# A change to a kernel

A Trainium2 kernel in Tile. Each change is traced through the code before it is run; then its result is given, and at the end why.

## The inputs

The reference program's inputs, by name, type and shape:

~~~text
x: float32 [16, 256, 256]
ctx_1024: float32 [16, 120, 256]
g_xattn: float32 [1]
g_ffn: float32 [1]
L0_xattn_pe: float32 [512, 64]
L0_xattn_W_in: float32 [256, 256]
L0_xattn_b_in: float32 [256]
L0_xattn_g_ln: float32 [256]
L0_xattn_beta_ln: float32 [256]
L0_xattn_Wp1: float32 [64, 320]
L0_xattn_bp1: float32 [320]
L0_xattn_Wp2: float32 [320, 256]
L0_xattn_bp2: float32 [256]
L0_xattn_a: float32 [1]
L0_xattn_g1: float32 [256]
L0_xattn_be1: float32 [256]
L0_xattn_W1a: float32 [256, 512]
L0_xattn_b1a: float32 [512]
L0_xattn_W1b: float32 [512, 256]
L0_xattn_b1b: float32 [256]
L0_xattn_g2: float32 [256]
L0_xattn_be2: float32 [256]
L0_xattn_W2a: float32 [256, 512]
L0_xattn_b2a: float32 [512]
L0_xattn_W2b: float32 [512, 256]
L0_xattn_b2b: float32 [256]
L0_ffn_Wm: float32 [256, 256]
L0_ffn_bm: float32 [256]
L0_ffn_expert_emb: float32 [32, 16]
L0_ffn_W1: float32 [16, 32, 128]
L0_ffn_b1: float32 [16, 128]
L0_ffn_W2: float32 [16, 128, 32]
L0_ffn_b2: float32 [16, 32]
L0_ffn_Wo: float32 [256, 256]
L0_ffn_bo: float32 [256]
~~~

## The kernel

This version passes the check below. Parts that the changes do not touch are left out, as marked.

~~~python
from contextlib import ExitStack
from functools import partial
from itertools import chain
import concourse.bass as bass
import concourse.tile as tile
from concourse import mybir
from concourse.masks import make_identity
from concourse._compat import with_exitstack
FP = mybir.dt.float32
FR = mybir.dt.float32r
I32 = mybir.dt.int32
AF = mybir.ActivationFunctionType
ALU = mybir.AluOpType
AX = mybir.AxisListType
PSUM = bass.MemoryType.PSUM
DRAM = bass.MemoryType.DRAM
P = 128
B, L, D = 16, 256, 256
S = 120
SH = S // 2
SQ = SH // 2
LF = 512
DPOS = 64
DP1 = DPOS + D
DFF = 2 * D
NM = DFF // P
H, HD, E, I = 8, 32, 16, 128
NT = B * L // P
NB = 8
TB = 512
EPS = 1e-5
PW = 320
CH = 8
NK = P // CH
KST = 3 * HD + 2
GE = 2
AHEAD = 2
COPIES = 4
LOG2E = 1.4426950408889634
MAGIC = 1.5 * 2**23 + 127
EXP2 = (-0.00132646, 0.00967162, -0.05550735, 0.2402224, -0.69314698)
NH = 3
WIN = L + SQ
N1 = 4
FINISH = 8 * 3 * D
ROUTE = 12 * TB + 6 * TB
MLP = 24 * TB + 12 * NM * D
IDLE = 2 * TB
PARTS = 1, 1, 1
HALVES = ("turn", "first", "turn", "first"), ("conv", "second", "conv", "second")
PREPARE = 20
LAG = 2
LOAD = E + 2
LASTS = 20, 20
SWITCH = 16, 16
COLS, at = {}, 0
# ... lines 57 to 62 left out
NCOL = at
ROWS_Z = {n: i * D for i, n in enumerate(("b_in", "g_ln", "beta_ln"))}
ROWS = {n: i * D for i, n in enumerate(("b1b", "b2b", "bo"))}
NROW = 3 * D
# ... lines 67 to 70 left out
):
    nc = tc.nc
    dram = ctx.enter_context(tc.tile_pool(name="dram", bufs=1, space=DRAM))
    base = ctx.enter_context(tc.tile_pool(name="base", bufs=1))
    const = ctx.enter_context(tc.tile_pool(name="const", bufs=1))
    small = ctx.enter_context(tc.tile_pool(name="small", bufs=2))
    x_tiles = x.rearrange("(t p) d -> p t d", p=P)
    out_tiles = out.rearrange("(t p) d -> p t d", p=P)
    cv = const.tile([P, NCOL], FP, name="cv")
    ident = const.tile([P, P], FP, name="ident")
    rev = const.tile([P, E], FP, name="rev")
    Y = const.tile([P, NT, D], FP, name="Y")
    mv1 = const.tile([P, NT, 2], FP, name="mv1")
    mv2 = const.tile([P, NT, 2], FP, name="mv2")
    mv3 = const.tile([P, NT, 2], FP, name="mv3")
    def col(name, i=0, n=P):
        c = COLS[name] + i
        return cv[0:n, c : c + 1]
    def scalar(name, func):
        t = const.tile([P, 1], FP, name=f"s_{name}")
        nc.scalar.activation(t, col(name), func)
        return t
    def split(hi, lo, src, scale, eng=None):
        eng = eng or nc.vector
        eng.tensor_scalar(hi, src, scale, None, ALU.mult)
        nc.vector.scalar_tensor_tensor(lo, src, scale, hi.bitcast(FP), ALU.mult, ALU.subtract)
    def rsqrt_eps(*args, **kwargs):
        gen = rsqrt_some(*args, **kwargs)
        try:
            while True:
                next(gen)
        except StopIteration as e:
            return e.value
    def rsqrt_some(name, v, n, parts=P, twice=False, pool=small, bufs=2):
        m = 2 * n if twice else n
        ve, r, t = (
            pool.tile([P, m], FP, name=f"{name}_{k}", tag=f"{name}_{k}", bufs=bufs)[0:parts]
            for k in ("ve", "r", "t")
        )
        nc.vector.tensor_scalar(ve[:, 0:n], v, EPS, None, ALU.add)
        if twice:
            nc.vector.tensor_scalar(ve[:, n:], v, 1 + EPS, EPS * EPS, ALU.mult, ALU.add)
        nc.vector.tensor_scalar(
            t.bitcast(I32), ve.bitcast(I32), 1, None, ALU.arith_shift_right
        )
        nc.vector.tensor_scalar(
            r.bitcast(I32), t.bitcast(I32), -1.0, float(0x5F3759DF), ALU.mult, ALU.add
        )
        for _ in range(3):
            yield
            nc.vector.scalar_tensor_tensor(t, r, -0.5, r, ALU.mult, ALU.mult)
            nc.vector.tensor_tensor(t, t, ve, ALU.mult)
            nc.vector.scalar_tensor_tensor(r, t, 1.5, r, ALU.add, ALU.mult)
        return r
    def stats(mv, i, src, parts=P):
        st = small.tile([P, 6], FP, name="bn", tag="bn", bufs=4)[0:parts]
        nc.vector.bn_stats(st, src)
        nc.vector.bn_aggr(mv[0:parts, i, :], st)
    def offset(mean, r, n):
        off = small.tile([P, n], FP, name="off", tag=f"off{n}", bufs=4)
        nc.vector.scalar_tensor_tensor(off, mean, -1.0, r, ALU.mult, ALU.mult)
        return off
    def normed(dst, src, mv, t0, r, off=None):
        mean = mv[:, t0 : t0 + 4, 0]
        for j in range(4):
            c = slice(j, j + 1)
            if off is not None:
                nc.scalar.activation(
                    dst[:, j, :], src[:, j, :], AF.Identity, bias=off[:, c], scale=r[:, c]
                )
            else:
                nc.vector.tensor_scalar(
                    dst[:, j, :], src[:, j, :], mean[:, c], r[:, c], ALU.subtract, ALU.mult
                )
    def parted(dst, src, row, n):
        for j in range(0, 4, 4 // n):
            k = slice(j, j + 4 // n)
            nc.gpsimd.tensor_tensor(
                dst[:, k, :], src[:, k, :], row.unsqueeze(1).to_broadcast([P, 4 // n, D]), ALU.add
            )
    def three(out, pairs):
        n = len(pairs)
        for i, ((l_hi, l_lo), (r_hi, r_lo)) in enumerate(pairs):
            for j, (l, r) in enumerate(((l_hi, r_hi), (l_hi, r_lo), (l_lo, r_hi))):
                nc.tensor.matmul(
                    out=out, lhsT=l, rhs=r, start=(i == 0 and j == 0),
                    stop=(i == n - 1 and j == 2),
                )
    def shift_through(ps, w, be, b, dst):
        for m in range(NM):
            for k in range(2):
                nc.tensor.matmul(
                    out=ps[:, m : m + 1], lhsT=w[:, k, bass.ts(m, P)], rhs=col(be, k),
                    start=(k == 0), stop=(k == 1),
                )
            yield
        c = COLS[b]
        nc.vector.tensor_tensor(dst, ps[:, 0:NM], cv[:, c : c + NM], ALU.add)
    def pair(pool, name, shape, bufs=1):
        return tuple(
            pool.tile(shape, FR, name=f"{name}_{k}", tag=f"{name}_{k}", bufs=bufs)
            for k in ("hi", "lo")
        )
    def turn(job, bank, place=None):
        job.nt = place or pair(base, "nt", [P, 2, TB])
        for k in range(2):
            ps = bank("turn")
            for j in range(4):
                nc.tensor.transpose(ps[:, bass.ts(j, P)], job.n[:, j, bass.ts(k, P)], ident)
            hi, lo = (t[:, k] for t in job.nt)
            nc.scalar.copy(hi, ps)
            nc.vector.tensor_tensor(lo, ps, hi.bitcast(FP), ALU.subtract)
            yield 4 * P
    def project(ps, job, w, m):
        hi, lo = job.nt
        c = bass.ts(m, P)
        three(ps, [((w[0][:, k, c], w[1][:, k, c]), (hi[:, k], lo[:, k])) for k in range(2)])
    behind = {}
    def first(job, bank, w, b, bh, by_table):
        job.s = []
        for m in range(NM):
            ps = bank("first")
            project(ps, job, w, m)
            if job.room:
                hi, lo, f = job.room(m)
            else:
                hi, lo = pair(s_in[0], "s", [P, TB], s_in[1])
                f = base.tile([P, TB], FP, name="silu", tag="silu", bufs=2)
            job.s.append((hi, lo))
            if by_table:
                nc.scalar.activation(hi, ps, AF.Silu, bias=b[:, m : m + 1])
                behind["act"] = nc.scalar.activation(f, ps, AF.Silu, bias=b[:, m : m + 1])
            else:
                nc.scalar.activation(f, ps, AF.Tanh, bias=bh[:, m : m + 1], scale=0.5)
                nc.vector.tensor_scalar(f, f, 0.5, 0.5, ALU.mult, ALU.add)
                nc.vector.scalar_tensor_tensor(f, ps, b[:, m : m + 1], f, ALU.add, ALU.mult)
                nc.vector.tensor_copy(hi, f)
            eng = nc.vector if by_table and m >= NM // 2 else nc.gpsimd
            ins = eng.tensor_tensor(lo, f, hi.bitcast(FP), ALU.subtract)
            if eng is nc.gpsimd:
                behind["pool"] = ins
            yield 6 * TB
    def second(job, bank, v, done, wide, bias=None):
        s = job.s
        def part(ps, j2, j, k, halves, whole):
            c = bass.ts(2 * j2 + j, P)
            for i, (l, r) in halves:
                nc.tensor.matmul(
                    out=ps[:, j, :], lhsT=s[k][l][:, c], rhs=v[r][:, k],
                    start=(k == 0 and i == 0 and not (whole and (j or bias))),
                    stop=(k == NM - 1 and i == 2 and not (whole and not j)),
                )
        halves = tuple(enumerate(((0, 0), (0, 1), (1, 0))))
        def two():
            return bank("second").rearrange("p (j d) -> p j d", j=2)
        if wide:
            both = [two(), two()]
            if bias:
                for ps in both:
                    nc.tensor.matmul(
                        out=ps, lhsT=bias[0], rhs=bias[1].unsqueeze(1).to_broadcast([2 * HD, 2, D]),
                        start=True, stop=False,
                    )
            for k in range(NM):
                for h in (halves[:2], halves[2:]):
                    for j in range(4):
                        part(both[j // 2], j // 2, j % 2, k, h, True)
                if k < NM - 1:
                    yield
            for j2 in range(2):
                done(j2, both[j2])
            yield
            return
        for j2 in range(2):
            ps = two()
            for j in range(2):
                for k in range(NM):
                    part(ps, j2, j, k, halves, False)
                if j == 0:
                    yield 3 * NM * D
            done(j2, ps)
            yield 3 * NM * D
    class Mlp2:
        def __init__(self, i, room=None):
            self.i, self.room = i, room
        def norms(self):
            t0 = 4 * self.i
            for j in range(4):
                stats(mv2, t0 + j, Y[:, t0 + j, :])
            self.r = rsqrt_eps("r2", mv2[:, t0 : t0 + 4, 1], 4)
        def load(self):
            t0 = 4 * self.i
            self.x = base.tile([P, 4, D], FP, name="xr", tag="xr")
            nc.sync.dma_start(self.x, x_tiles[:, t0 : t0 + 4, :])
        def prep(self):
            t0 = 4 * self.i
            self.n = base.tile([P, 4, D], FP, name="n", tag="n")
            normed(self.n, Y[:, t0 : t0 + 4, :], mv2, t0, self.r)
        def stream(self):
            t0 = 4 * self.i
            nc.vector.scalar_tensor_tensor(
                self.x, Y[:, t0 : t0 + 4, :], tgx, self.x, ALU.mult, ALU.add
            )
            parted(self.x, self.x, tb2b, PARTS[0])
        def first(self, bank):
            return first(self, bank, w2, b2f, b2h, self.i < 2)
        def second(self, bank):
            t0 = 4 * self.i
            def done(j2, ps):
                y = Y[:, t0 + 2 * j2 : t0 + 2 * j2 + 2, :]
                nc.vector.scalar_tensor_tensor(
                    y, ps, tgx, self.x[:, 2 * j2 : 2 * j2 + 2, :], ALU.mult, ALU.add
                )
                for j in (t0 + 2 * j2, t0 + 2 * j2 + 1):
                    stats(mv3, j, Y[:, j, :])
            return second(self, bank, v2, done, self.i < 2)
# ... lines 287 to 301 left out
    NG = 4 * H
    grp = [P, NG, E]
    g_d = {}
    class Route:
        def __init__(self, i):
            self.i = i
        def norms(self):
            t0 = 4 * self.i
            self.r = rsqrt_eps("r3", mv3[:, t0 : t0 + 4, 1], 4)
        def prep(self):
            t0 = 4 * self.i
            y = Y[:, t0 : t0 + 4, :]
            self.n = base.tile([P, 4, D], FP, name="n", tag="n")
            normed(self.n, y, mv3, t0, self.r)
        def shift(self):
            y = Y[:, 4 * self.i : 4 * self.i + 4, :]
            parted(y, y, tbo, PARTS[2])
        def first(self, bank):
            self.t = pair(route, "t", [P, 2, TB])
            self.td = dram.tile([2, 2, P, TB], FP, name="t_d", tag="t_d", bufs=2)
            for q in range(2):
                hi, lo = (t[:, q] for t in self.t)
                ps = bank("first")
                project(ps, self, wm, q)
                nc.scalar.activation(hi, ps, AF.Identity, bias=col("bm", q))
                nc.vector.scalar_tensor_tensor(
                    lo, ps, col("bm", q), hi.bitcast(FP), ALU.add, ALU.subtract
                )
                for k, t in enumerate((hi, lo)):
                    nc.sync.dma_start(self.td[q, k], t.bitcast(FP))
                yield 6 * TB
        def second(self, bank):
            ps = bank("second")
            pairs = [((bd[0][:, q], bd[1][:, q]), tuple(t[:, q] for t in self.t)) for q in range(2)]
            three(ps, pairs)
            yield from self.choose(ps)
        def choose(self, ps):
            lg = route.tile([P, TB], FP, name="gt", tag="gt")
            nc.vector.transpose(lg, ps)
            lg = lg.rearrange("p (g e) -> p g e", e=E)
            def t3(name):
                return route.tile(grp, FP, name=name, tag=name)
            def t2(name):
                return small.tile([P, NG], FP, name=name, tag=name, bufs=1)
            def wide(t):
                return t.unsqueeze(2).to_broadcast(grp)
# ... lines 348 to 354 left out
            if self.i:
                yield from exp(d, ex, c, one)
            else:
                nc.scalar.activation(ex, d, AF.Exp)
            yield
# ... lines 360 to 384 left out
            gt = route.tile([P, TB], FP, name="gt", tag="gt")
            nc.vector.transpose(gt, self.ex.rearrange("p g e -> p (g e)"))
            yield
            gd = dram.tile([H, COPIES, E, TB], FP, name="g_d", tag="g_d", bufs=2)
            for k in range(COPIES):
                nc.sync.dma_start(gd[:, k], gt)
            g_d[self.i] = gd
    def some(gen, n=1):
        for _ in range(n):
            next(gen, None)
    def fetch_gates(n, t):
        per = 2 * E // GE
        i, q, e = n // per, n % per // (E // GE), n % (E // GE) * GE
        src = bass.AP(
            tensor=g_d[i].tensor, offset=g_d[i].offset + (4 * q * COPIES * E + e) * TB,
            ap=[[E * TB, 4 * COPIES], [0, HD // COPIES], [1, GE * TB]],
        )
        nc.sync.dma_start(t.rearrange("p e t -> p (e t)"), src)
    def load_stacks(i, td):
        for q in range(2):
            t = stacks[(2 * i + q) % 3]
            for part, k in enumerate((0, 1, 0)):
                nc.sync.dma_start(
                    t[bass.ts(part, HD)].bitcast(FP), td[q, k].rearrange("(h r) t -> r h t", r=HD)
                )
    with ExitStack() as ph:
        banks = {
            name: ph.enter_context(tc.tile_pool(name=f"b_{name}", bufs=2, space=PSUM))
            for name in ("turn", "first", "second", "conv")
        }
        def bank(name):
            return banks[name].tile([P, TB], FP, name=f"b_{name}", tag=f"b_{name}")
        early = ph.enter_context(tc.tile_pool(name="early", bufs=2, side="right"))
        s_in = early, NM + 2
        cst = ph.enter_context(ExitStack())
        conv_p = cst.enter_context(tc.tile_pool(name="conv_p", bufs=1, side="right"))
        front_st = ph.enter_context(ExitStack())
        front = front_st.enter_context(tc.tile_pool(name="front", bufs=1))
        zn = conv_p.tile([P, P // 2, 2, 3 * B], FP, name="zn")
        w1 = tuple(early.tile([P, 2, DFF], FR, name=f"w1_{k}", bufs=1) for k in ("hi", "lo"))
        v1 = tuple(early.tile([P, NM, D], FR, name=f"v1_{k}", bufs=1) for k in ("hi", "lo"))
        filt_d = dram.tile([D, 2 * PW], FP, name="filt_d")
        xs, hankel = {}, {}
        bc = front.tile([P, NROW], FP, name="bc", bufs=1)
        def row(name):
            return bc[:, ROWS[name] : ROWS[name] + D]
        def load_x(i):
            xs[i] = early.tile([P, 4, D], FP, name="xb", tag="xb", bufs=3)
            queue = nc.gpsimd if 2 <= i <= N1 else nc.sync
            queue.dma_start(xs[i], x_tiles[:, 4 * i : 4 * i + 4, :])
        def hank_tile():
            return conv_p.tile([P, CH * WIN], FP, name="hk", tag="hk", bufs=NH)
        def load_hankel(n):
            t = hank_tile().rearrange("p (c w) -> p c w", c=CH)
            for g in range(2):
                for par in range(2):
                    src = bass.AP(
                        tensor=filt_d.tensor,
                        offset=filt_d.offset + (g * P + n * CH) * 2 * PW + par * PW,
                        ap=[[1, SQ], [2 * PW, CH], [1, WIN]],
                    )
                    o = g * P // 2 + par * SQ
                    nc.sync.dma_start(t[o : o + SQ], src)
            hankel[n] = t
        def staged(src, k, n, queue):
            t = early.tile([P, 4 * D], FP, name="stage", tag="stage", bufs=2)
            t = t.rearrange("p (k n) -> p k n", n=n)[:, 0:k]
            queue.dma_start(t, src)
            return t
# ... lines 454 to 458 left out
        wp2 = f2[:, LF + DP1 : LF + DP1 + 3 * D].rearrange("p (m d) -> p m d", m=3)
        nc.sync.dma_start(cv, cols)
        nc.sync.dma_start(pe_sb, pe_t)
        nc.sync.dma_start(wp1, Wp1)
        nc.sync.dma_start(wp2[:, 0:2, :], Wp2[0 : 2 * P, :].rearrange("(c p) n -> p c n", p=P))
        nc.sync.dma_start(wp2[0:DPOS, 2, :], Wp2[2 * P : DP1, :])
        w_in = front.tile([P, 2, D], FP, name="w_in")
        nc.scalar.dma_start(w_in, W_in.rearrange("(c p) n -> p c n", p=P))
# ... lines 467 to 473 left out
        def load_ctx(g):
            nc.scalar.dma_start(ctx_sb[g], ctx_r[:, :, bass.ts(g, 4 * P)])
        load_ctx(0)
        b_in = front.tile([P, D], FP, name="b_in")
        nc.gpsimd.memset(b_in, 0.0)
        nc.scalar.dma_start(b_in[0:1], rows_z[0:D].unsqueeze(0))
        gz = front.tile([P, 2, P], FP, name="gz")
# ... lines 481 to 501 left out
        ones = front.tile([P, 8 * TB // P], FR, name="ones")
        nc.gpsimd.memset(ones.bitcast(FP), 1.0)
        nc.scalar.copy(ones, ones.bitcast(FP))
        unit = dram.tile([P, 8 * TB // P], FP, name="unit")
        nc.scalar.dma_start(unit, ones.bitcast(FP))
        pick = early.tile([2 * HD, P], FR, name="pick", bufs=1)
# ... lines 508 to 512 left out
        def two_parts(t, src):
            nc.vector.tensor_copy(t, src[0 : 2 * HD])
            nc.vector.tensor_tensor(t[low], src[low], t[low].bitcast(FP), ALU.subtract)
        one_row = front.tile([P, P // 2], FP, name="one_row")
        nc.gpsimd.memset(one_row, 0.0)
        nc.gpsimd.memset(one_row[0:1], 1.0)
        both = front.tile([P, P], FP, name="both")
# ... lines 520 to 525 left out
        for w in (w_in[:, 0], w_in[:, 1], b_in[0:1]):
            n = w.shape[0]
            mean = front.tile([P, 1], FP, name="w_mean", tag="w_mean", bufs=3)[0:n]
# ... lines 529 to 531 left out
        b1_in = early.tile([2 * HD, D], FR, name="b1_in", bufs=1)
        two_parts(b1_in, row("b1b"))
        nc.gpsimd.memset(zn[:, :, :, B : 2 * B], 0.0)
        filt = front.tile([P, 2, 2, PW], FP, name="filt")
# ... lines 536 to 539 left out
        nea = const.tile([P, 1], FP, name="nea")
# ... lines 541 to 568 left out
        class Context:
            def __init__(self, half):
                self.half = half
            def product(self):
                self.ss = front.tile([P, 16], FP, name="ss", tag="ss", bufs=2)
                for t in range(4):
# ... lines 575 to 591 left out
                    sq = front.tile([P, 4, P], FP, name="sq", tag="sq")
# ... lines 593 to 598 left out
            def norm(self):
                var = bank("turn")[:, 0:16]
                nc.tensor.matmul(out=var, lhsT=both, rhs=self.ss, start=True, stop=True)
                rz = rsqrt_eps("rz", var, 16, pool=front)
                for j in range(16):
                    b, k = 8 * self.half + j // 2, j % 2
                    nc.vector.scalar_tensor_tensor(
                        zn[:, :, k, b : b + 2 * B + 1 : 2 * B],
                        z_sb[:, 4 * self.half + j // 4, j % 4].rearrange("p (r e) -> p r e", e=2),
                        rz[:, j : j + 1], gz[:, 1].rearrange("p (r e) -> p r e", e=2),
                        ALU.mult, ALU.add,
                    )
# ... lines 611 to 613 left out
        def roots(first, last):
            for _ in some_roots(first, last):
                pass
        def some_roots(first, last):
            n, t = 4 * (last - first), slice(4 * first, 4 * last)
            r = yield from rsqrt_some(f"r1{first}", mv1[:, t, 1], n, twice=True, pool=early, bufs=1)
            both = [(r[:, k : k + n], offset(mv1[:, t, 0], r[:, k : k + n], n)) for k in (n, 0)]
            for i in range(first, last):
                c = bass.ts(i - first, 4)
                root[i] = [(r[:, c], off[:, c]) for r, off in both]
        def early_roots():
            for first, last in ((2, N1), (N1, NB)):
                for i in range(first, last):
                    t = conv_p.tile([P, 4, D], FP, name="xt", tag="xt", bufs=2)
                    nc.gpsimd.dma_start(t, x_tiles[:, 4 * i : 4 * i + 4, :])
                    for j in range(4):
                        stats(mv1, 4 * i + j, t[:, j, :])
                        if j % 2:
                            yield
                yield from some_roots(first, last)
                yield
        class Mlp1:
            room = None
            def __init__(self, i):
                self.i = i
            def norms(self):
                i = self.i
                if i + 1 < NB and i + 1 not in xs:
                    load_x(i + 1)
                self.x = xb = xs.pop(i)
                if i < 2:
                    for j in range(4):
                        stats(mv1, 4 * i + j, xb[:, j, :])
                    roots(i, i + 1)
            def prep(self):
                i, t0, xb = self.i, 4 * self.i, self.x
                (r_n, off_n), (r_x, off_x) = root[i]
                self.n = early.tile([P, 4, D], FP, name="n1", tag="n1")
                normed(self.n, xb, mv1, t0, r_n, off_n if i > N1 else None)
                normed(xb, xb, mv1, t0, r_x, off_x)
            def first(self, bank):
                return first(self, bank, w1, b1f, None, True)
            def second(self, bank):
                def done(j2, ps):
                    nonlocal done_b
                    xb = self.x[:, 2 * j2 : 2 * j2 + 2, :]
                    t = 4 * self.i + 2 * j2
                    y = Y[:, t : t + 2, :]
                    d = done_k * CH
                    def part(t, c):
                        return t.rearrange("p j (g d) -> p j g d", g=2)[:, :, :, c]
                    was, to_be = slice(0, d), slice(d, P)
                    if d:
                        x_c, y_c = part(xb, was), part(y, was)
                        nc.vector.tensor_tensor(x_c, part(ps, was), x_c, ALU.add)
                        nc.gpsimd.tensor_tensor(y_c, x_c, y_c, ALU.mult)
                    if d < P:
                        nc.vector.tensor_tensor(
                            part(y, to_be), part(ps, to_be), part(xb, to_be), ALU.add
                        )
                    done_b += 1
                return second(self, bank, v1, done, True, (pick, b1_in))
        y4 = Y.rearrange("p (b h) (g d) -> p h b g d", h=2, g=2)
        turned = {}
        def conv_mm(n):
            hk = hankel.pop(n)
            outs = [bank("conv") for g in range(2)]
            t = conv_p.tile([P, 2, L], FP, name="cvs", tag="cvs", bufs=2)
# ... lines 682 to 715 left out
        def conv():
            for k in range(NK):
                conv_mm(k)
                if k:
                    conv_turn(k - 1)
                yield
            conv_turn(NK - 1)
            yield
        b1f, b2f, b2h = (const.tile([P, NM], FP, name=n) for n in ("b1f", "b2f", "b2h"))
        def folded(t, g, be, b, w, f):
            for _ in shift_through(bank("first"), t, be, b, f):
                yield
            for k in range(2):
                split(w[0][:, k], w[1][:, k], t[:, k], col(g, k))
# ... lines 730 to 737 left out
        for _ in turn(m0, bank):
# ... lines 739 to 742 left out
        for _ in m0.first(bank):
            pass
        tb2b = const.tile([P, D], FP, name="tb2b")
        nc.vector.tensor_scalar(tb2b, row("b2b"), tgx, None, ALU.mult)
        tbo = const.tile([P, D], FP, name="tbo")
        nc.vector.tensor_scalar(tbo, row("bo"), tgf, None, ALU.mult)
        front_st.close()
        late = ctx.enter_context(tc.tile_pool(name="late", bufs=1))
        w2 = pair(late, "w2", [P, 2, DFF])
        v2 = pair(late, "v2", [P, NM, D])
        def halves(parts, src):
            with tc.issue_after(behind["act"].ins):
                nc.scalar.copy(parts[0], src)
            with tc.issue_after(behind["pool"].ins):
                nc.gpsimd.tensor_tensor(parts[1], src, parts[0].bitcast(FP), ALU.subtract)
        def early_weights():
            t = staged(W2a.rearrange("(c p) n -> p c n", p=P), 2, DFF, nc.gpsimd)
            yield from folded(t, "g2", "be2", "b2a", w2, b2f)
            nc.vector.tensor_scalar(b2h, b2f, 0.5, None, ALU.mult)
            yield
            t = staged(W2b.rearrange("(c p) n -> p c n", p=P), NM, D, nc.gpsimd)
            halves(v2, t)
            yield
        def units(t):
            nc.sync.dma_start(
                t[3 * HD : KST].rearrange("p h t -> p (h t)").bitcast(FP),
                unit.rearrange("(r p) c -> r (p c)", r=2),
            )
        def late_weights():
            def parts(dst, src):
                nc.scalar.copy(dst[0], src)
                nc.gpsimd.tensor_tensor(dst[1], src, dst[0].bitcast(FP), ALU.subtract)
            t_wm = staged(Wm.rearrange("(c p) n -> p c n", p=P), 2, D, nc.sync)
            t = early.tile([P, 4 * D], FP, name="stage", tag="stage", bufs=2)
            t = t.rearrange("p (q c) -> p q c", c=P)[:, 0:2]
            nc.gpsimd.memset(t, 0.0)
            for q in range(2):
                for g in range(4):
                    nc.sync.dma_start(t[bass.ts(g, HD), q, bass.ts(4 * q + g, E)], emb)
            yield
            parts(wm, t_wm)
            parts(bd, t)
            yield
            ts = []
            for q in range(2):
                ee = slice(8 * q, 8 * q + 8)
                t = early.tile([P, 4 * D], FP, name="stage", tag="stage", bufs=2)
                t = t.rearrange("p (e i) -> p e i", i=I)[0:KST]
                for g in range(3):
                    nc.sync.dma_start(t[bass.ts(g, HD)], W1[ee].rearrange("e h i -> h e i"))
                for k in range(2):
                    nc.sync.dma_start(
                        t[3 * HD + k : 3 * HD + k + 1], b1[ee].unsqueeze(0)
                    )
                ts.append((wst[0:KST, ee], t))
            nc.sync.dma_start(w2s, W2.rearrange("e i o -> i e o"))
            yield
            low, top = slice(2 * HD, KST), slice(3 * HD, 3 * HD + 1)
            for w, t in ts:
                nc.scalar.copy(w, t)
                nc.gpsimd.tensor_tensor(w[low], t[low], w[low].bitcast(FP), ALU.subtract)
            for w, t in ts:
                nc.scalar.copy(w[top], t[top])
            yield
            t = staged(Wo.rearrange("(c p) n -> p c n", p=P), 2, D, nc.sync)
            yield
            parts(wo, t)
            yield
        jobs = [m0] + [Mlp1(i) for i in range(1, NB)]
        side, weights, since = conv(), chain(early_roots(), early_weights()), 0
        def mixed(gen, n=9):
            nonlocal since
            for _ in range(n):
                if next(gen, gen) is gen:
                    break
                since += 1
                if since % 2 == 0:
                    some(side)
                some(weights)
        def mlps1(first, last):
            for n in range(first, last):
                job, nxt, soon = (jobs[k] if k < NB else None for k in (n, n + 1, n + 2))
                if soon:
                    soon.norms()
                rest = job.second(bank)
                mixed(rest, 1)
                if nxt:
                    mixed(turn(nxt, bank))
                ahead = nxt.first(bank) if nxt else iter(())
                for gen in (rest, ahead, rest, ahead):
                    mixed(gen, 1)
                mixed(rest)
                if soon and n < last - 1:
                    soon.prep()
                mixed(ahead)
        jobs[1].norms()
        jobs[1].prep()
        mlps1(0, N1)
        some(side, NK + 1)
        cst.close()
        late2 = ctx.enter_context(tc.tile_pool(name="late2", bufs=1))
        route = ctx.enter_context(tc.tile_pool(name="route", bufs=1))
        wm = pair(late2, "wm", [P, 2, D])
        bd = pair(late2, "bd", [P, 2, P])
        wst = late2.tile([P, E, I], FR, name="wst")
        wo = pair(late2, "wo", [P, 2, D])
        w2s = late2.tile([I, E, HD], FP, name="w2s")
        stacks = [late2.tile([P, 4, TB], FR, name=f"stack{k}") for k in range(3)]
        ctx.enter_context(tc.manual_schedule())
        def last_bank(_):
            return bank("conv")
        def room(m):
            f = route.tile([P, TB], FP, name="silu0", tag=("c", "d")[m % 2])
            return stacks[0][:, m], stacks[1][:, m], f
        place = tuple(stacks[2][:, 2 * k : 2 * k + 2] for k in range(2))
        def whole(*gens):
            for gen in gens:
                for _ in gen:
                    pass
        mlp20, mlp21, route0 = Mlp2(0, room), Mlp2(1), Route(0)
        weights = late_weights()
        some(weights)
        mlp20.load()
        mlp20.norms()
        mlp20.prep()
        jobs[5].prep()
        some(weights)
        whole(jobs[4].second(bank))
        whole(turn(mlp20, last_bank, place))
        whole(turn(jobs[5], bank))
        mlp20.stream()
        some(weights)
        whole(mlp20.first(last_bank))
        some(weights)
        whole(mlp20.second(last_bank))
        for t in stacks[:2]:
            units(t)
        route0.norms()
        route0.prep()
        whole(jobs[5].first(bank))
        jobs[6].norms()
        jobs[6].prep()
        whole(turn(route0, last_bank, place))
        route0.shift()
        rest = jobs[5].second(bank)
        some(rest, 2)
        whole(route0.first(last_bank))
        whole(rest)
        some(weights)
        def behind_it():
            yield from turn(jobs[6], bank)
            yield from jobs[6].first(bank)
            jobs[7].norms()
            jobs[7].prep()
            yield from jobs[6].second(bank)
            yield from turn(jobs[7], bank)
            yield from jobs[7].first(bank)
            mlp21.load()
            mlp21.norms()
            mlp21.prep()
            yield from jobs[7].second(bank)
            yield from turn(mlp21, bank)
            mlp21.stream()
            yield from mlp21.first(bank)
            yield from mlp21.second(bank)
        rest = behind_it()
        for n, _ in enumerate(route0.second(last_bank)):
            if n == 0:
                load_stacks(0, route0.td)
            some(rest)
        first_gates = [stacks[2][:, 2 * k : 2 * k + 2].bitcast(FP) for k in range(2)]
        for n, t in enumerate(first_gates):
            fetch_gates(n, t)
        whole(rest)
        whole(weights)
    with ExitStack() as ph:
        hps_p, eo_p, aux_p = (
            ph.enter_context(tc.tile_pool(name=name, bufs=2, space=PSUM))
            for name in ("hps", "eo", "aux")
        )
        exps = ph.enter_context(tc.tile_pool(name="exps", bufs=1, side="right"))
        combs, gates, due, now = {}, {}, {}, 0
        def later(d, f, *args):
            due.setdefault(now + d, []).append(partial(f, *args))
        def spawn(d, gen):
            def go():
                if next(gen, gen) is not gen:
                    later(1, go)
            later(d, go)
        def bank():
            return aux_p.tile([P, TB], FP, name="aux", tag="aux")
        def load_gates(n):
            t = exps.tile([P, GE, TB], FP, name="gates", tag="gates", bufs=AHEAD + 1)
            fetch_gates(n, t)
            gates[n] = t
        def hidden(i, q, e, g2):
            st = stacks[(2 * i + q) % 3]
            ps = hps_p.tile([I, 2, TB], FP, name="hps", tag="hps")
            for g in range(2):
                nc.tensor.matmul(
                    out=ps[:, g, :], lhsT=wst[0:KST, e, :], rhs=st[0:KST, 2 * g2 + g, :],
                    start=True, stop=True,
                )
            t = exps.tile([I, 2, TB], FP, name="hid", tag="hid", bufs=6)
            nc.scalar.activation(t, ps, AF.Gelu)
            return t
        def combine(n, i, q, e, hid):
# ... lines 950 to 952 left out
            eo = eo_p.tile([P, TB], FP, name="eo", tag="eo")
            for g in range(4):
                nc.tensor.matmul(
                    out=eo[bass.ts(g, HD)], lhsT=w2s[:, e, :], rhs=hid[g // 2][:, g % 2, :],
                    start=True, stop=True,
                )
            if e == 0:
                combs[i, q] = exps.tile([P, TB], FP, name="comb", tag="comb", bufs=2)
            comb = combs[i, q]
            to = comb if e == 0 else exps.tile([P, TB], FP, name="part", tag="part", bufs=2)
# ... lines 963 to 965 left out
            if e == E - 1:
                later(2, parts_of, i, q, comb)
        def parts_of(i, q, comb):
            high, low = combs[i, q] = pair(exps, "split", [P, TB], 2)
            nc.vector.tensor_copy(high, comb)
            eng = nc.gpsimd if i + 1 < NB else nc.vector
            eng.tensor_tensor(low, comb, high.bitcast(FP), ALU.subtract)
        def finish(i):
            for j2 in range(2):
                ps = bank().rearrange("p (j d) -> p j d", j=2)
                for j in range(2):
                    c = bass.ts(2 * j2 + j, P)
                    three(ps[:, j, :], [
                        (tuple(t[:, c] for t in combs[i, q]), (wo[0][:, q], wo[1][:, q]))
                        for q in range(2)
                    ])
                    if j:
                        later(1, finished, i, j2, ps)
                    yield
        def finished(i, j2, ps):
            t0 = 4 * i + 2 * j2
            yy = Y[:, t0 : t0 + 2, :]
            nc.vector.scalar_tensor_tensor(yy, ps, tgf, yy, ALU.mult, ALU.add)
            later(1, nc.sync.dma_start, out_tiles[:, t0 : t0 + 2, :], yy)
        def half(ps, job, w, m, k):
            hi, lo = job.nt
            c = bass.ts(m, P)
            for j, (l, r) in enumerate(((0, hi), (1, hi), (0, lo))):
                nc.tensor.matmul(
                    out=ps, lhsT=w[l][:, k, c], rhs=r[:, k],
                    start=(k == 0 and j == 0), stop=(k == 1 and j == 2),
                )
        def heads(job):
            job.t = pair(route, "t", [P, 2, TB])
            job.td = dram.tile([2, 2, P, TB], FP, name="t_d", tag="t_d", bufs=2)
            for q in range(2):
                ps = bank()
                for k in range(2):
                    half(ps, job, wm, q, k)
                    if k:
                        later(1, headed, job, q, ps)
                    yield
        def headed(job, q, ps):
            hi, lo = (t[:, q] for t in job.t)
            nc.scalar.activation(hi, ps, AF.Identity, bias=col("bm", q))
            nc.vector.scalar_tensor_tensor(
                lo, ps, col("bm", q), hi.bitcast(FP), ALU.add, ALU.subtract
            )
            for k, t in enumerate((hi, lo)):
                later(1 + k, nc.sync.dma_start, job.td[q, k], t.bitcast(FP))
        def logits(job):
            ps = bank()
            for q in range(2):
                rs = tuple(t[:, q] for t in job.t)
                for j, (l, r) in enumerate(((0, 0), (0, 1), (1, 0))):
                    nc.tensor.matmul(
                        out=ps, lhsT=bd[l][:, q], rhs=rs[r], start=(q == 0 and j == 0),
                        stop=(q == 1 and j == 2),
                    )
                if q:
                    spawn(1, job.choose(ps))
                yield
        def layer(job):
            job.s = []
            for m in range(NM):
                ps = bank()
                for k in range(2):
                    half(ps, job, w2, m, k)
                    if k:
                        later(1, silu, job, m, ps)
                    yield
        def silu(job, m, ps):
            f, u = (base.tile([P, TB], FP, name=n, tag="silu", bufs=2) for n in ("silu", "u"))
            nc.scalar.activation(f, ps, AF.Tanh, bias=b2h[:, m : m + 1], scale=0.5)
            nc.scalar.activation(u, ps, AF.Identity, bias=b2h[:, m : m + 1], scale=0.5)
            hi, lo = pair(exps, "s", [P, TB], NM)
            job.s.append((hi, lo))
            nc.vector.scalar_tensor_tensor(f, f, 1.0, u, ALU.add, ALU.mult)
            nc.vector.tensor_copy(hi, f)
            nc.gpsimd.tensor_tensor(lo, f, hi.bitcast(FP), ALU.subtract)
        def layer2(job):
            for j2 in range(2):
                ps = bank().rearrange("p (j d) -> p j d", j=2)
                for j in range(2):
                    c = bass.ts(2 * j2 + j, P)
                    for k in range(NM):
                        for i, (l, r) in enumerate(((0, 0), (0, 1), (1, 0))):
                            nc.tensor.matmul(
                                out=ps[:, j, :], lhsT=job.s[k][l][:, c], rhs=v2[r][:, k],
                                start=(k == 0 and i == 0), stop=(k == NM - 1 and i == 2),
                            )
                        if k == NM - 1 and j:
                            later(1, gated, job, j2, ps)
                        if k % 2:
                            yield
        def gated(job, j2, ps):
            t0 = 4 * job.i + 2 * j2
            nc.vector.scalar_tensor_tensor(
                Y[:, t0 : t0 + 2, :], ps, tgx, job.x[:, 2 * j2 : 2 * j2 + 2, :], ALU.mult, ALU.add
            )
            for j in range(2):
                later(1, stats, mv3, t0 + j, Y[:, t0 + j, :])
        def norm_some(job, mv, j):
            t0 = 4 * job.i + j
            for k in range(2):
                nc.vector.tensor_scalar(
                    job.n[:, j + k, :], Y[:, t0 + k, :], mv[:, t0 + k, 0:1],
                    job.r[:, j + k : j + k + 1], ALU.subtract, ALU.mult,
                )
        def lay_some(job, j):
            if not j:
                t = exps.tile([P, 4, D], FP, name="laid", tag="laid")
                job.lay = t.rearrange("p j d -> p (j d)")
            v = job.lay.rearrange("p (b j t) -> p b j t", j=4, t=HD)
            for k in range(j, j + 2):
                nc.vector.transpose(v[:, :, k, :], job.n[:, k, :])
            if j:
                later(1, lay_down, job)
        def lay_down(job):
            job.laid = dram.tile([2 * P, TB], FP, name="laid_d", tag="laid_d", bufs=4)
            for a in range(4):
                nc.sync.dma_start(
                    job.laid.rearrange("(b i) (a c) -> a i b c", i=HD, a=4)[a],
                    job.lay[bass.ts(a, HD)].rearrange("p (b c) -> p b c", c=P),
                )
        def normal(job, mv):
            job.n = base.tile([P, 4, D], FP, name="n", tag="n")
            norm_some(job, mv, 0)
            yield
            norm_some(job, mv, 2)
            lay_some(job, 0)
            yield
            lay_some(job, 2)
        def fetch(job):
            t = base.tile([P, 4, D], FP, name="n", tag="n")
            job.turned = t.rearrange("p j d -> p (j d)").rearrange("p (k c) -> p k c", k=2)
            nc.sync.dma_start(job.turned, job.laid.rearrange("(k f) c -> f k c", k=2))
        def split_laid(job):
            job.nt = pair(base, "nt", [P, 2, TB])
            for k in range(2):
                hi, lo = (t[:, k].rearrange("p (j a t) -> p j a t", j=4, t=HD) for t in job.nt)
                src = job.turned[:, k].rearrange("p (a j t) -> p j a t", j=4, t=HD)
                nc.vector.tensor_copy(hi, src)
                nc.gpsimd.tensor_tensor(lo, src, hi.bitcast(FP), ALU.subtract)
                yield
        def stream(job):
            t0 = 4 * job.i
            job.x = base.tile([P, 4, D], FP, name="xr", tag="xr")
            nc.sync.dma_start(job.x, x_tiles[:, t0 : t0 + 4, :])
            for _ in range(3):
                yield
            for j in range(0, 4, 2):
                v = job.x[:, j : j + 2, :]
                nc.vector.scalar_tensor_tensor(
                    v, Y[:, t0 + j : t0 + j + 2, :], tgx, v, ALU.mult, ALU.add
                )
                yield
                nc.gpsimd.tensor_tensor(
                    v, v, tb2b.unsqueeze(1).to_broadcast([P, 2, D]), ALU.add
                )
        def shifted(job):
            for j in range(4):
                t = 4 * job.i + j
                nc.gpsimd.tensor_tensor(Y[:, t, :], Y[:, t, :], tbo, ALU.add)
                yield
        def early_stats():
            for t in range(12, NT):
                stats(mv2, t, Y[:, t, :])
                if t % 2:
                    yield
            r = yield from rsqrt_some("r2", mv2[:, 12:NT, 1], NT - 12)
            for i in range(3, NB):
                mlps[i].r = r[:, 4 * i - 12 : 4 * i - 8]
        routes = {i: Route(i) for i in range(1, NB)}
        mlps = {i: Mlp2(i) for i in range(2, NB)}
        def begun(i):
            a, m, m3 = routes.get(i + 1), mlps.get(i + 2), mlps.get(i + 3)
            if i == 0:
                at = {"split": 0, "heads": range(2, 6), "logits": (7, 8)}
                yield (3,), partial(fetch, m)
                yield (6,), partial(spawn, 0, split_laid(m))
                yield (9,), partial(spawn, 0, stream(m))
                yield (1,), partial(spawn, 0, early_stats())
                yield range(9, 17), layer(m)
                yield range(18, 26), layer2(m)
            else:
                at = {"split": 5, "heads": range(7, 11), "logits": (11, 12)}
                if a:
                    yield (2,), partial(fetch, a)
                    yield (15,), partial(spawn, 0, shifted(a))
                if m:
                    yield range(0, 4), layers.pop(i + 2)
                    yield (8,), partial(spawn, 0, stream(m))
                    yield range(18, 26), layer2(m)
                yield (4, 5, 13, 14), finish(i - 1)
            if a:
                yield (at["split"],), partial(spawn, 0, split_laid(a))
                yield at["heads"], heads(a)
                yield at["logits"], logits(a)
                if i == 0:
                    yield (E - LAG + 1,), lambda: units(stacks[2])
                yield (E - LAG + 1,), lambda: load_stacks(i + 1, a.td)
            if m:
                yield (28,), lambda: spawn(0, rooted(routes[i + 2]))
            if m3:
                yield (8 + 8 * (not i),), partial(spawn, 0, normal(m3, mv2))
                yield (22,), partial(fetch, m3)
                yield (25,), partial(spawn, 0, split_laid(m3))
                layers[i + 3] = layer(m3)
                yield range(28, 32), layers[i + 3]
        layers = {}
        def rooted(job):
            job.norms()
            yield
            yield from normal(job, mv3)
        def before():
            nonlocal now
            a, m = routes[1], mlps[2]
            for j in range(4):
                stats(mv2, 8 + j, Y[:, 8 + j, :])
            m.r = rsqrt_eps("r2", mv2[:, 8:12, 1], 4)
            a.norms()
            for job, mv in ((a, mv3), (m, mv2)):
                whole(normal(job, mv))
                now += 1
                run_due()
                later(1, fetch, job) if job is a else None
            whole(shifted(a))
            now += 1
            run_due()
        def run_due():
            for f in due.pop(now, ()):
                f()
        now = -9
        gates.update(enumerate(first_gates))
        per = 2 * E
        steps = [(i, q, e) for i in range(NB) for q in range(2) for e in range(E)]
        hids = {n: [hidden(*steps[n], g2) for g2 in range(2)] for n in range(LAG)}
        before()
        for n, step in enumerate(steps):
            now = n
            i, s = n // per, n % per
            if s == 0:
                at_step = {}
                for when, what in begun(i):
# ... lines 1211 to 1218 left out
            if n % GE == GE - 1 and n // GE + AHEAD < len(steps) // GE:
                load_gates(n // GE + AHEAD)
            run_due()
            for what in at_step.get(s, ()):
                if callable(what):
                    what()
                else:
                    next(what)
            run_due()
        for _ in range(2):
            now += 1
            run_due()
        whole(finish(NB - 1))
        for _ in range(3):
            now += 1
            run_due()
def kernel(**inputs):
    import numpy as np
    import concourse.bacc as bacc
    from concourse.bass_utils import run_bass_kernel_spmd
    given = {k: np.asarray(v) for k, v in inputs.items()}
    xa = {k[len("L0_xattn_") :]: v for k, v in given.items() if k.startswith("L0_xattn_")}
    ff = {k[len("L0_ffn_") :]: v for k, v in given.items() if k.startswith("L0_ffn_")}
    cols = np.zeros((P, NCOL), np.float32)
    def put(name, v):
        v = v.reshape(-1, v.shape[-1]) if v.ndim > 1 else v.reshape(-1, min(P, v.shape[0]))
        cols[: v.shape[1], COLS[name] : COLS[name] + v.shape[0]] = v.T
    put("bp1", xa["bp1"][: 2 * P])
# ... lines 1247 to 1250 left out
    put("b2", np.tile(ff["b2"], (1, P // HD)))
# ... lines 1252 to 1277 left out
    for name, a in args.items():
        a = np.ascontiguousarray(a)
        arrays[f"in_{name}"] = a
        aps.append(
            nc.dram_tensor(
# ... lines 1283 to 1285 left out
    aps.append(nc.dram_tensor("out_0", (B * L, D), FP, kind="ExternalOutput").ap())
# ... lines 1287 to 1291 left out
~~~

## The check

Each version is built for the chip and then run in the instruction-level simulator with its race detector on. The run must end, and the outputs must be finite and agree with the reference within bounds. A version can fail by a data race, a semaphore race, a deadlock, NaN or inf, wrong values, a read of memory that it has not written, or a refusal by the build. The simulator fills memory that was never written with NaN and refuses most reads of bytes that still belong to an earlier tile. Tile gives a tile its slot at its first write; tiles of one tag take their slots in the order in which the code first writes them, while other ready work may be reordered; a deadlock over slots is found when the kernel is built. The race detector takes semaphore waits and drains, with what follows from them, as order. Queue order serves between TensorE's matmuls and transposes, except in the row-tile case below; on another engine it does not order a compute instruction's write after an earlier compute instruction's read, whatever the distance. It also counts as data races, when nothing orders them, two engines on one PSUM bank and 32-partition quadrant, reads included; two matmuls from different row tiles of one tiling mode into one bank and quadrant; and two Pool instructions in which different Q7 cores both read or both write the same 16 partitions, the cores being counted from each operand's start partition. A wait on an engine's compute instruction covers its earlier compute instructions. Most reads of SBUF or PSUM bytes last written under another tensor's name are refused, padding included.

## Change 1, to the kernel above

~~~diff
--- before.py
+++ after.py
@@ -407,6 +407,23 @@
                 nc.sync.dma_start(
                     t[bass.ts(part, HD)].bitcast(FP), td[q, k].rearrange("(h r) t -> r h t", r=HD)
                 )
+    def lay_some(job, j):
+        v = job.lay.rearrange("p j d -> p (j d)").rearrange("p (b j t) -> p b j t", j=4, t=HD)
+        for k in range(j, j + 2):
+            nc.vector.transpose(v[:, :, k, :], job.n[:, k, :])
+    def lay_down(job):
+        job.laid = dram.tile([2 * P, TB], FP, name="laid_d", tag="laid_d", bufs=4)
+        for a in range(4):
+            nc.sync.dma_start(
+                job.laid.rearrange("(b i) (a c) -> a i b c", i=HD, a=4)[a],
+                job.lay[bass.ts(a, HD)]
+                .rearrange("p j d -> p (j d)")
+                .rearrange("p (b c) -> p b c", c=P),
+            )
+    def fetch(job):
+        t = base.tile([P, 4, D], FP, name="n", tag="n")
+        job.turned = t.rearrange("p j d -> p (j d)").rearrange("p (k c) -> p k c", k=2)
+        nc.sync.dma_start(job.turned, job.laid.rearrange("(k f) c -> f k c", k=2))
     with ExitStack() as ph:
         banks = {
             name: ph.enter_context(tc.tile_pool(name=f"b_{name}", bufs=2, space=PSUM))
@@ -860,6 +877,8 @@
                 for _ in gen:
                     pass
         mlp20, mlp21, route0 = Mlp2(0, room), Mlp2(1), Route(0)
+        routes = {i: Route(i) for i in range(1, NB)}
+        mlps = {i: Mlp2(i) for i in range(2, NB)}
         weights = late_weights()
         some(weights)
         mlp20.load()
@@ -900,11 +919,29 @@
             mlp21.load()
             mlp21.norms()
             mlp21.prep()
-            yield from jobs[7].second(bank)
+            rest = jobs[7].second(bank)
+            for _ in range(2):
+                next(rest)
+                yield
             yield from turn(mlp21, bank)
             mlp21.stream()
             yield from mlp21.first(bank)
+            m = mlps[2]
+            m.norms()
+            m.prep()
+            lay(m)
             yield from mlp21.second(bank)
+            yield from rest
+            a = routes[1]
+            a.norms()
+            a.prep()
+            lay(a)
+            fetch(a)
+        def lay(job):
+            job.lay = early.tile([P, 4, D], FP, name="n1", tag="n1")
+            for j in (0, 2):
+                lay_some(job, j)
+            lay_down(job)
         rest = behind_it()
         for n, _ in enumerate(route0.second(last_bank)):
             if n == 0:
@@ -1072,34 +1109,16 @@
                     job.n[:, j + k, :], Y[:, t0 + k, :], mv[:, t0 + k, 0:1],
                     job.r[:, j + k : j + k + 1], ALU.subtract, ALU.mult,
                 )
-        def lay_some(job, j):
-            if not j:
-                t = exps.tile([P, 4, D], FP, name="laid", tag="laid")
-                job.lay = t.rearrange("p j d -> p (j d)")
-            v = job.lay.rearrange("p (b j t) -> p b j t", j=4, t=HD)
-            for k in range(j, j + 2):
-                nc.vector.transpose(v[:, :, k, :], job.n[:, k, :])
-            if j:
-                later(1, lay_down, job)
-        def lay_down(job):
-            job.laid = dram.tile([2 * P, TB], FP, name="laid_d", tag="laid_d", bufs=4)
-            for a in range(4):
-                nc.sync.dma_start(
-                    job.laid.rearrange("(b i) (a c) -> a i b c", i=HD, a=4)[a],
-                    job.lay[bass.ts(a, HD)].rearrange("p (b c) -> p b c", c=P),
-                )
         def normal(job, mv):
             job.n = base.tile([P, 4, D], FP, name="n", tag="n")
             norm_some(job, mv, 0)
             yield
             norm_some(job, mv, 2)
+            job.lay = exps.tile([P, 4, D], FP, name="laid", tag="laid")
             lay_some(job, 0)
             yield
             lay_some(job, 2)
-        def fetch(job):
-            t = base.tile([P, 4, D], FP, name="n", tag="n")
-            job.turned = t.rearrange("p j d -> p (j d)").rearrange("p (k c) -> p k c", k=2)
-            nc.sync.dma_start(job.turned, job.laid.rearrange("(k f) c -> f k c", k=2))
+            later(1, lay_down, job)
         def split_laid(job):
             job.nt = pair(base, "nt", [P, 2, TB])
             for k in range(2):
@@ -1136,17 +1155,16 @@
             r = yield from rsqrt_some("r2", mv2[:, 12:NT, 1], NT - 12)
             for i in range(3, NB):
                 mlps[i].r = r[:, 4 * i - 12 : 4 * i - 8]
-        routes = {i: Route(i) for i in range(1, NB)}
-        mlps = {i: Mlp2(i) for i in range(2, NB)}
         def begun(i):
             a, m, m3 = routes.get(i + 1), mlps.get(i + 2), mlps.get(i + 3)
             if i == 0:
-                at = {"split": 0, "heads": range(2, 6), "logits": (7, 8)}
-                yield (3,), partial(fetch, m)
-                yield (6,), partial(spawn, 0, split_laid(m))
+                at = {"split": 2, "heads": range(4, 8), "logits": (8, 9)}
+                yield (4,), partial(fetch, m)
+                yield (8,), partial(spawn, 0, split_laid(m))
+                yield (15,), partial(spawn, 0, shifted(a))
                 yield (9,), partial(spawn, 0, stream(m))
                 yield (1,), partial(spawn, 0, early_stats())
-                yield range(9, 17), layer(m)
+                yield range(10, 18), layer(m)
                 yield range(18, 26), layer2(m)
             else:
                 at = {"split": 5, "heads": range(7, 11), "logits": (11, 12)}
@@ -1178,30 +1196,13 @@
             job.norms()
             yield
             yield from normal(job, mv3)
-        def before():
-            nonlocal now
-            a, m = routes[1], mlps[2]
-            for j in range(4):
-                stats(mv2, 8 + j, Y[:, 8 + j, :])
-            m.r = rsqrt_eps("r2", mv2[:, 8:12, 1], 4)
-            a.norms()
-            for job, mv in ((a, mv3), (m, mv2)):
-                whole(normal(job, mv))
-                now += 1
-                run_due()
-                later(1, fetch, job) if job is a else None
-            whole(shifted(a))
-            now += 1
-            run_due()
         def run_due():
             for f in due.pop(now, ()):
                 f()
-        now = -9
         gates.update(enumerate(first_gates))
         per = 2 * E
         steps = [(i, q, e) for i in range(NB) for q in range(2) for e in range(E)]
         hids = {n: [hidden(*steps[n], g2) for g2 in range(2)] for n in range(LAG)}
-        before()
         for n, step in enumerate(steps):
             now = n
             i, s = n // per, n % per
~~~

### Trace

1. The diff, in order.
 - `lay_some`, `lay_down` and `fetch` move above the PSUM-bank phase. `lay_some` now flattens `job.lay` itself. DRAM tag `laid_d` (`bufs=4`) and base tag `n` (1 slot) are as before.
 - `routes` and `mlps` are built in the first phase.
 - `behind_it`: `jobs[7].second` is started, advanced twice and kept in a local `rest`. Then come `turn(mlp21)`, `mlp21.first`, norms, prep and lay of `mlps[2]`, `mlp21.second`, `yield from rest`, norms, prep and lay of `routes[1]`, and `fetch(a)`. Touched, among others: PSUM tags `b_turn`, `b_first`, `b_second`; base `n`, `nt`; early `s_hi`/`s_lo`.
 - New `lay(job)`: a tile of early tag `n1` (2 slots), four transposes, four DMAs.
 - `normal` makes the `laid` tile in exps and schedules `lay_down`.
 - `begun(0)`: split at 2, heads 4..7, logits 8, 9, fetch(m) at 4, its split at 8, shift at 15, layer 10..17.
 - `before()`, its call and `now = -9` go.

2. Names and closures. `rest` is assigned inside `behind_it`, so it is local there and distinct from the outer `rest = behind_it()`. `lay` is defined before that generator is advanced. `mlps[2]` has `room=None`, and its `r` comes from `m.norms()` ahead of `m.prep()`. No name is missing.

3. Early tag `s`, from `s_in = early, NM + 2`: 6 slots for hi and 6 for lo. `jobs[7].first` fills four pairs. Does `mlp21.first`, with four more, find room while `jobs[7].second` is unfinished? In the wide branch each trip of `for k in range(NM)` runs all matmuls of `s[k]`, then yields for k < 3. The two `next(rest)` calls cover k=0 and k=1, so pairs 0 and 1 have had their last read. Held: pairs 2 and 3. Free: 2 spare + 2 released = 4. The four pairs of `mlp21.first` fit exactly.

4. PSUM tag `b_second`. The pools are made with `bufs=2`, and `bank("second")` draws from that pool. `Mlp1.second` calls `second(self, bank, v1, done, True, (pick, b1_in))`. Its wide branch does `both = [two(), two()]`, and the bias matmuls write both tiles on the first `next`. So `jobs[7]` occupies slots 0 and 1 from there on.
 Their remaining accesses are the k=2 and k=3 matmuls and the reads in `done(j2, both[j2])`. All are issued by later trips:
 - trip 3: k=2, yield;
 - trip 4: k=3, then `done(0)` and `done(1)`, yield.
 Two trips were taken, so neither slot has been read when `turn(mlp21, bank)` starts.

5. Do the jobs between use other tags? `turn` uses `bank("turn")`: two tiles, each read by the scalar copy and the subtract. `mlp21.first` uses `bank("first")`: four tiles over two slots, each read in its own trip. `m.norms`, `m.prep` and `lay(m)` use no PSUM. Nothing here needs `b_second`.

6. `yield from mlp21.second(bank)` stands before `yield from rest`. `Mlp2.second` returns `second(self, bank, v2, done, self.i < 2)`. With i=1, wide is True, and `both = [two(), two()]` asks for a third and fourth tile of `b_second`. The first write is the start matmul of `part(both[0], ...)` with k=0. It needs slot 0, which is released only after `jobs[7]`'s k=2, k=3 matmuls and its `done(0, both[0])`. Those are traced only in `yield from rest`, after all of `mlp21.second`.

7. Could the release still come first? Under free scheduling the k=2 matmuls of `jobs[7]` are ready (inputs `s[2]`, `v1`) and could overtake the blocked matmul. But `ctx.enter_context(tc.manual_schedule())` is entered before this part and stays open, so this section is taken to keep the order as written. TensorE then meets `mlp21`'s k=0 matmul first and waits for a slot whose release needs matmuls that lie behind it in TensorE's own stream. The Trainium skill's TensorE page says matmuls start and complete in program order and only weight loads are pulled ahead, so the hardware queue offers no escape. Does the passing order avoid this? There `yield from jobs[7].second(bank)` finishes both `done` calls before `mlp21.second` starts. The similar hold of `jobs[5].second` crosses only `route0.first(last_bank)`, which takes `conv` banks. Neither has a second claimant of `b_second`; the new code does. This is a slot cycle.

8. Could the caller finish `rest` earlier? The outer loop and `whole(rest)` only advance `behind_it`; its inner `rest` is reachable nowhere else. The interleaving with `route0.second` does not alter the order between the two `second` generators.

9. Base tag `n`, 1 slot. `mlp21.n` is last read in `turn(mlp21)`. `m.n` is written after `mlp21.first` and read by `lay(m)`; `a.n` next, read by `lay(a)`; then the `fetch(a)` tile. `split_laid(a)` reads that at steps 2 and 3, and `fetch(m)` writes at step 4. Each reader is issued before the next writer.

10. Early tag `n1`, 2 slots. The tiles of `jobs[6]` and `jobs[7]` have been transposed in their turns, and `lay(m)` and `lay(a)` take slots after that. The layout has 4·D = 1024 columns, viewed as b=8, j=4, t=32, all written by k=0..3 before `lay_down`. Nothing unwritten is read. The DRAM read in `fetch` is tracked against the four writes of `laid`.

11. The data of `a.norms()`: `mv3` for tiles 4..7 is written in `mlp21.second`'s `done`, before `a.norms()`. `m.norms()` reads Y tiles 8..11, finished by `jobs[2]`. Values would be right if the order could run.

12. Timing in `begun(0)`. Heads at 4..7 read the `nt` written at 2 and 3. `headed` for q=1 runs at step 8 in the first `run_due`, before logits at 8 and 9. `split_laid(m)` at 8 and 9 rewrites `nt` after the heads; `layer(m)` runs 10..17. The last `silu` is at 18, before `layer2`. The shift of Y 4..7 runs at 15..18, after `a.prep` has read Y. Removing `before()` leaves `now` at 0 and nothing due at negative steps. No fault here. The inside of `choose` is left out and not used.

13. Weighing. The `s` slots close exactly, and `n`, `n1` and the step table close. The two-slot `b_second` does not: `mlp21.second` claims both slots while `jobs[7].second` still holds them, the matmuls that its freeing reads need being written later on the same engine, under the manual schedule. The one doubt is how strictly the manual schedule keeps the written order. The forecast is a deadlock over slots, met at build.

Verdict before the run: it deadlocks (chance of passing: 6 in 100).

### Result

The version deadlocked.

~~~text
DeadlockException: Deadlock detected!
Tile b_second_3032 (needed by I-3034, InstMatmult from kernel.py::218) is waiting for a slot of tag 'b_second' (without tag= or offset=, a tile's tag is its name) of pool 'b_second' (bufs=2); all of that tag's slots are held by b_second_2892, b_second_2893.
If the tiles on a line above must be live at the same time, raise bufs= for their tag or give some of them another tag.
  line 1288, in kernel: with tile.TileContext(nc, schedule_with_timeline_sim=True) as tc:
~~~

## Trying a fix

Step 6 found it. b_second_2892 and b_second_2893 are the `both` pair of `jobs[7].second`; b_second_3032, needed by I-3034, is the first tile of `mlp21.second`. With bufs=2, the kept `rest` must finish before `mlp21.second` starts, yet may stay behind `mlp21.first` and `lay(m)`.

~~~diff
--- before.py
+++ after.py
@@ -931,6 +931,6 @@
             m.prep()
             lay(m)
+            yield from rest
             yield from mlp21.second(bank)
-            yield from rest
             a = routes[1]
             a.norms()
~~~

Both `done` calls of `jobs[7]` now precede the claim on `b_second`, and they wait on nothing written later. Two trips still release two `s` pairs, so `mlp21.first` finds its four. `a.norms()` still follows `mlp21.second`, which writes its `mv3`. The number of yields is unchanged. The remaining risk is a fault that the build stop hid, in the earlier `lay` and `fetch`, the moved steps of `begun(0)`, or left-out lines. Chance of passing: 84 in 100.

The patched version passed the check.

The run confirms that the swap removes the slot deadlock and that no hidden fault fails the check; it was not run on a chip. The patch cures the fault. It gives up starting `mlp21.second` while `jobs[7].second` is unfinished, and keeps the rest of the change. "must finish" holds only while both draw from `b_second`: passing `last_bank` to `mlp21.second` is another possible place, not tried.

## Why change 1 failed

The deciding rule, from the check's description, is that a tile takes its slot at its first write. A paused generator keeps each tile's slot until that tile's last use, and here the last reads were written behind the new claim and, under the manual schedule, stayed there. Before the change, `yield from jobs[7].second(bank)` ran to its end before `turn(mlp21, bank)`, so both tiles were read out before `mlp21.second` asked for any.

On a chip. The build stops while the instructions are being ordered, so no program exists and nothing reaches a chip.

The trace in hindsight. The forecast was right, and by the true cause. Step 6 decided it, with steps 4 and 7 giving the trips taken and the order. Step 13's doubt, how strictly the manual schedule keeps the written order, is settled for this place: the pending matmuls did not come to free a slot.

Step 11's claim that Y tiles 8..11 were finished by `jobs[2]` is too strong. By the counts in `mixed`, `conv()` has made 13 of its 17 trips when the `done` calls of `jobs[2]` run, so the last columns are left to later calls of `conv_turn`, whose body is left out. By the same counts the 17th trip is made inside `mlps1(0, N1)`, during its pass n = 3, before this section, so the step's conclusion about the values is not hurt.

The patched version keeps the `s`, `n`, `n1` and step-table changes of steps 3, 9, 10 and 12, and its pass raises no objection to them. The trace named no second fault, and none showed.

To carry over. When a generator that holds slots of a tag, in PSUM or SBUF, is paused across other work under a manual schedule, check whether that work needs more slots of the same tag than are free before the generator's last uses of its tiles are issued.
